# A change to a kernel

A Trainium2 kernel in raw Bass. Each change is traced through the code before it is run; then its result is given, and at the end why.

## The inputs

The reference program's inputs, by name, type and shape:

~~~text
x: float32 [1024, 768]
src: int32 [16384]
dst: int32 [16384]
L0_gnn_W1: float32 [768, 6144]
L0_gnn_a_src1: float32 [8, 768]
L0_gnn_a_dst1: float32 [8, 768]
L0_gnn_b1: float32 [6144]
L0_gnn_W2: float32 [6144, 768]
L0_gnn_a_src2: float32 [1, 768]
L0_gnn_a_dst2: float32 [1, 768]
L0_gnn_b2: float32 [768]
L1_gnn_W: float32 [768, 768]
L1_gnn_b: float32 [768]
~~~

## The kernel

This version passes the check below. Parts that the changes do not touch are left out, as marked.

~~~python
from contextlib import ExitStack
import concourse.bass as bass
from concourse import mybir
P = 128
F32 = mybir.dt.float32
F32R = mybir.dt.float32r
F16 = mybir.dt.float16
BF16 = mybir.dt.bfloat16
I32 = mybir.dt.int32
U16 = mybir.dt.uint16
ALU = mybir.AluOpType
ACT = mybir.ActivationFunctionType
SLOPE = 0.2
EPS_DEN = 1e-16
EPS_LN = 1e-5
FAR = -1e38
XS = 1024.0
DIGIT = 4096
START = 16
def f32(ap):
    return ap.bitcast(F32)
class Sems:
    def __init__(self, nc, ctx):
        self.nc, self.ctx = nc, ctx
    def __call__(self, name):
        return self.ctx.enter_context(self.nc.semaphore(name))
def layer_one(nc, env):
# ... lines 28 to 30 left out
    N, D = x.shape
    E = src.shape[0]
    H = a_s1.shape[0]
    NT, KT = N // P, D // P
    HALF = N // 2
    DT = HALF // P
    CH = E // P
    CG = DIGIT // P
    NG = CH // CG
    RING = 8
    S = START
    assert CH == CG * NG and 2 * KT * H == CG * (NG - 1) and NT == 8 and KT == 6 and CG == 32
    with ExitStack() as ctx:
        def sb(name, shape, dt):
            return ctx.enter_context(nc.sbuf_tensor(name, shape, dt))
        sem = Sems(nc, ctx)
        ps = ctx.enter_context(nc.psum_tensor("ps", [P, 8, 512], F32))
        h2ps = ps[:, 0:6, :]
        bank = [ps[:, 6, :], ps[:, 7, :]]
        xh = sb("xh", [P, NT, D], F16)
        xl = sb("xl", [P, NT, D], F16)
        lc = sb("lc", [P, NT, 2 * H], F32)
        lc02 = sb("lc02", [P, NT, 2 * H], F32)
        b1c = sb("b1c", [P, H * KT], F32)
        ident = sb("ident", [P, P], F32)
        ident_b = sb("ident_b", [P, P], BF16)
        ta = sb("ta", [P, 2, HALF], F32)
        tb = sb("tb", [P, 2, HALF], F32)
        psums = sb("p_sums", [P, 2, HALF], F32)
        rden = sb("rden", [P, HALF], F32)
        as_row = sb("as_row", [P, N], F32)
        junk = sb("junk_m", [P, 2, N], BF16)
        top = sb("top", [P, 4, DT], F32)
        ab = [sb(f"ab{i}", [P, 2, DT], F32) for i in range(2)]
        b1u = [sb(f"b1u{i}", [P, KT], F32) for i in range(2)]
        psum_high = sb("p_sums_high", [P, HALF], F32R)
        psum_low = sb("p_sums_low", [P, HALF], F32R)
        ones = sb("ones", [P, P], F32R)
        ones16 = sb("ones16", [P, P], F16)
        V = sb("V", [P, KT, 2 * H], F32)
        work = env["work"]
        zt, ut, et = (work[:, 2 * i:2 * i + 2, :] for i in range(3))
        with ExitStack() as counting:
            def early(name, shape, dt):
                return counting.enter_context(nc.sbuf_tensor(name, shape, dt))
# ... lines 76 to 99 left out
        ab_rows = [sb(f"ab_rows{i}", [P, 2, HALF], F32) for i in range(2)]
        def flat(ap):
            letters = "abcd"[:len(ap.shape) - 1]
            return ap.rearrange(f"p {' '.join(letters)} -> p ({' '.join(letters)})") if len(letters) > 1 else ap
# ... lines 104 to 115 left out
        def xT(k):
            return xT_front[:, k, :] if k < 4 else xT_back[:, k - 4, :]
# ... lines 118 to 148 left out
        s_lc = sem("logit_columns_kept")
# ... lines 150 to 155 left out
        m_first = sem("first_rows_ready")
        m_fkept = sem("first_rows_kept")
# ... lines 158 to 168 left out
        m_abr = [sem(f"ab_rows_loaded{i}") for i in range(2)]
        m_b1 = sem("b1_columns_taken")
        m_terms = sem("exponent_terms_made")
        m_expo = sem("exponents_made")
        m_exp = sem("exponentials_made")
        m_p = sem("weights_made")
        m_ph = sem("weights_high")
        m_pl = sem("weights_low")
        m_sum = sem("weights_summed")
# ... lines 178 to 205 left out
        FIRST_ACT = {0: CG, 1: 14, 2: 8, 3: CG}
        AHEAD = NT // 2
        def by_act(c):
            return c % CG >= FIRST_ACT[c // CG]
        def made_by(c, act):
            return sum(by_act(i) == act for i in range(c + 1))
        def counter(eng, u0):
            cache = {}
            def at(j, per, n):
                if isinstance(u0, int):
                    return (u0 + j) * per + n + S
                if per not in cache:
                    cache[per] = eng.snap(u0 * per)
                return cache[per] + (j * per + n + S)
            return at
        def reg(eng, v):
            return v if isinstance(v, int) else eng.snap(v)
        def slots_free(eng, c):
            if c >= RING:
                g, j = divmod(c - RING, CG)
                if j == CG - 1:
                    eng.wait_ge(s_bank, NT * (g + 1))
                else:
                    eng.wait_ge(s_used, (CG - 1) * g + j + 1)
        def load_stats(sp, v):
            hv, fv = (reg(sp, n) for n in (v % H, (v // H) % 2))
            sp.wait_ge(m_top, v * DT + S)
            sp.sem_inc(m_sp, 1)
            sp.dma_start(as_row[:], logit_rows[bass.ds(hv, 1), :].to_broadcast([P, N])).then_inc(m_as, 16)
            sp.dma_start(mask[:], mask_dram[bass.ds(fv, 1), :, :, :]).then_inc(m_mask, 16)
        def spread(sp, v, par):
            sp.wait_ge(m_ab, v + (1 + S))
            sp.sem_inc(m_sp, 1)
            sp.wait_ge(m_terms, v * NT + (S - NT))
            sp.sem_inc(m_sp, 1)
            sp.dma_start(ab_dram[par].rearrange("a (t p) -> p a t", p=P), ab[par][:],
                         allow_slow_non_contiguous=True).then_inc(m_abs, 16)
            sp.wait_ge(m_abs, v * 16 + (16 + S))
            sp.sem_inc(m_sp, 1)
            sp.dma_start(ab_rows[par][:], ab_dram[par].partition_broadcast(P)).then_inc(m_abr[par], 16)
        W1_AT = {0: 0, 1: 1, 7: 2, 8: 3, 9: 4, 10: 5}
        W2_AT = {0: 0, 7: 1, 9: 2, 10: 3, 11: 4, 12: 5}
        P_AT = {2: 0, 3: 1, 4: 2, 5: 3, 8: 4, 9: 5, 10: 6, 11: 7}
        USUAL = (W1_AT, W2_AT, P_AT, 12, 13, 6, 7)
        FIRST = ({6: 2, 8: 3, 9: 4, 10: 5}, {7: 0, 8: 1, 9: 2, 10: 3, 11: 4, 12: 5},
                 {6: 0, 7: 1, 8: 2, 9: 3, 10: 4, 11: 5, 12: 6, 13: 7}, 14, 15, None, None)
        SECOND = (W1_AT, W2_AT, {4: 0, 5: 1, 6: 2, 7: 3, 8: 4, 9: 5, 10: 6, 11: 7}, 12, 13, 13, 13)
        def plan(u):
            if isinstance(u, int) and u < 2:
                return (FIRST, SECOND)[u]
            return USUAL
        def load_w1(sp, u, at, j, i):
            head = reg(sp, u % H)
            c = reg(sp, head * KT + (i + 2)) if i < KT - 2 else reg(sp, reg(sp, (u + 1) % H) * KT + (i + 2 - KT))
            sp.wait_ge(m_w1l, at(j, KT, i + 1))
            sp.sem_inc(m_sp, 1)
            sp.dma_start(w1r[:, i % 2, :, :], W1v[:, :, bass.ds(c, 1), :]).then_inc(m_w1[i % 2], 16)
        def load_w2(sp, u, at, j, i):
            head = reg(sp, u % H)
            c = reg(sp, head * KT + (i + 2)) if i < KT - 2 else reg(sp, reg(sp, (u + 1) % H) * KT + (i + 2 - KT))
            sp.wait_ge(m_w2l, at(j, KT, i + 1))
            sp.sem_inc(m_sp, 1)
            sp.dma_start(w2r[:, i % 2, :], W2v[:, bass.ds(c, 1), :]).then_inc(m_w2[i % 2], 16)
# ... lines 269 to 295 left out
        def _(sp):
# ... lines 297 to 340 left out
            sp.wait_ge(m_mask, 16 * (2 * H + 2) + S)
            sp.wait_ge(m_abr[0], 16 * (H + 1) + S)
            for i in range(2):
                sp.wait_ge(m_w1[i], 16 * (KT * H + 1) + S)
                sp.wait_ge(m_w2[i], 16 * (KT * H + 1) + S)
        @block.gpsimd
        def _(pool):
            pool.memset(half_col, 0.5 - 0.75 / DIGIT).then_inc(s_const, 1)
            pool.iota(iota[:], pattern=[[1, N]], base=0, channel_multiplier=0,
                      allow_small_or_imprecise_dtypes=True).then_inc(s_const, 1)
            pool.memset(ident[:], 0.0).then_inc(s_const, 1)
            pool.wait_ge(s_const, 3)
            pool.affine_select(out=ident[:], in_=ident[:], compare_op=ALU.not_equal, fill=1.0, base=0,
                               pattern=[[-1, P]], channel_multiplier=1).then_inc(s_const, 1)
            pool.wait_ge(s_const, 4)
            pool.tensor_copy(ident_b[:], ident[:]).then_inc(s_const, 1)
            pool.memset(ones_raw, 1.0).then_inc(s_const, 1)
            pool.memset(ones16[:], 1.0).then_inc(s_const, 1)
        def low_digit(dve, g, b):
            dve.wait_ge(s_high, NT * g + b + 1)
            if g == 0:
                out, high = ct[:, b, 0:HALF], ct[:, b, HALF:N]
            else:
                out, high = digits[:, b, 0:HALF], digits[:, b, HALF:N]
                if g >= 2:
                    dve.wait_ge(s_add, NT * (g - 2) + b + 1)
            dve.scalar_tensor_tensor(out=out, in0=high, scalar=float(DIGIT), in1=ps[:, b, :], op0=ALU.mult,
                                     op1=ALU.add).then_inc(s_low, 1)
        def add_counts(dve, g, b, part):
            dve.wait_ge(s_low, NT * g + b + 1)
            if g >= 2:
                dve.wait_ge(s_add, NT * (g - 2) + b + 1)
            return dve.tensor_tensor(ct[:, b, part], ct[:, b, part], digits[:, b, part], ALU.add)
        def add_second_half(dve, b):
            dve.wait_ge(s_high, NT * (NG - 1) + b + 1)
            add_counts(dve, NG - 1, b, slice(HALF, N)).then_inc(s_addhi, 1)
        def averages(dve, n):
            if n == 0:
                dve.wait_ge(s_xsum, NT)
                dve.tensor_scalar(stat[:, 1, :], stat[:, 0, :], -1.0 / D, None, ALU.mult).then_inc(s_stat, 1)
                return
            if n == 1:
# ... lines 383 to 399 left out
        def w_sum(dve, q):
            h, r = divmod(q, 2 * KT)
            k, sd = divmod(r, 2)
            if r == 0:
                dve.wait_ge(s_a[h % 2], 32 * (h // 2 + 1))
            if sd == 0:
                dve.wait_ge(s_w[k], 16 * (h + 1))
            if q >= 2:
                dve.wait_ge(s_v, q - 1)
            dve.tensor_tensor_reduce(v_junk[:, q % 2, :], wv[:, k, :], arow[:, h % 2, sd, :], 1.0, 0.0, ALU.mult,
                                     ALU.add, V[:, k, sd * H + h:sd * H + h + 1]).then_inc(s_v, 1)
        def count_edges(dve):
            dve.wait_ge(s_edges, 32)
            dve.tensor_copy(edge_f[:, 0, :], edge_i[:, 0, :]).then_inc(s_prep, 1)
            dve.tensor_scalar(dst_low, edge_i[:, 1, :], HALF - 1, None, ALU.bitwise_and).then_inc(s_prep, 1)
            dve.wait_ge(s_prep, 1)
            dve.tensor_scalar(edge_i[:, 0, :], edge_i[:, 1, :], HALF.bit_length() - 1, None,
# ... lines 417 to 419 left out
            dve.tensor_scalar(edge_f[:, 2, :], edge_i[:, 0, :], -float(DIGIT + 1), 1.0, ALU.mult,
                              ALU.add).then_inc(s_prep, 1)
            dve.wait_ge(s_const, 2)
            dve.wait_ge(s_prep, 5)
            def one_hots(c):
                slots_free(dve, c)
                if by_act(c):
                    dve.tensor_scalar(src_hot[:, c % RING, :], iota[:], edge_f[:, 0, c:c + 1], edge_f[:, 6, c:c + 1],
                                      ALU.is_equal, ALU.mult).then_inc(s_src, 1)
                else:
                    dve.tensor_scalar(src_hot[:, c % RING, :], iota[:], edge_f[:, 0, c:c + 1], None,
                                      ALU.is_equal).then_inc(s_src, 1)
                    dve.tensor_scalar(dst_hot[:, c % RING, :], iota[:, 0:HALF], edge_f[:, 1, c:c + 1],
                                      edge_f[:, 2, c:c + 1], ALU.is_equal, ALU.mult).then_inc(s_dst_v, 1)
            for c in range(CH):
# ... lines 435 to 444 left out
                if g == 0:
                    if j == 3:
                        dve.tensor_scalar(edge_f[:, 3, :], edge_f[:, 1, :], -1.0, None, ALU.mult).then_inc(s_prep, 1)
                        dve.tensor_scalar(edge_f[:, 4, :], edge_i[:, 0, :], float(DIGIT - 1), 1.0, ALU.mult,
                                          ALU.add).then_inc(s_prep, 1)
                    elif j == 4:
                        dve.tensor_scalar(edge_f[:, 5, :], edge_i[:, 0, :], -float(DIGIT - 1), -1.0, ALU.mult,
                                          ALU.add).then_inc(s_prep, 1)
                        dve.tensor_scalar(edge_f[:, 6, :], edge_i[:, 0, :], -2.0, 1.0, ALU.mult,
                                          ALU.add).then_inc(s_prep, 1)
                    elif j == 5:
                        dve.wait_ge(s_prep, 9)
# ... lines 457 to 476 left out
        def maximum(dve, v, t, mask_t, as_row):
            dve.wait_ge(m_top, v * DT + (t - 1 + S))
            dve.sem_inc(m_turn, 1)
            dve.tensor_tensor_reduce(junk[:, t % 2, :], mask_t, as_row, 1.0, FAR, ALU.add, ALU.max,
                                     top[:, 0, t:t + 1]).then_inc(m_top, 1)
        def maxima_ab(dve, v, par):
            hv, tv = (reg(dve, n) for n in (v % H, ((v // H) % 2) * DT))
            ad = lc[:, bass.ds(tv, DT), bass.ds(hv + H, 1)].rearrange("p t o -> p (t o)")
            dve.wait_ge(m_top, v * DT + (DT + S))
            dve.tensor_tensor(top[:, 1, :], top[:, 0, :], ad, ALU.add).then_inc(m_small, 1)
            dve.wait_ge(m_small, v * 2 + (1 + S))
            dve.scalar_tensor_tensor(out=top[:, 2, :], in0=top[:, 1, :], scalar=SLOPE, in1=top[:, 1, :],
                                     op0=ALU.mult, op1=ALU.max).then_inc(m_small, 1)
            dve.wait_ge(m_small, v * 2 + (2 + S))
            dve.wait_ge(m_abs, v * 16 + S)
            dve.tensor_tensor(ab[par][:, 0, :], ad, top[:, 2, :], ALU.subtract)
            dve.scalar_tensor_tensor(out=ab[par][:, 1, :], in0=ad, scalar=SLOPE, in1=top[:, 2, :],
                                     op0=ALU.mult, op1=ALU.subtract).then_inc(m_ab, 1)
        def maxima(dve, v, par):
            dve.wait_ge(m_as, v * 16 + (16 + S))
            dve.wait_ge(m_mask, v * 16 + (16 + S))
            dve.wait_ge(m_ab, v + S)
            for t in range(DT):
                maximum(dve, v, t, mask[:, t, :], as_row[:])
            maxima_ab(dve, v, par)
        def slot(x, s, first):
            if first and s % 3 == 2:
                return work[:, 0 if x is ta else 1, :]
            return x[:, s % (3 if first else 2), :]
        def exponent_terms(dve, at, j, s, par, hv, first=False):
            rows = [ab_rows[par][:, a, :] for a in range(2)]
            second = isinstance(hv, int) and hv == 1
            if first:
                if s == 0:
                    rows = [bank[1], bank[0]]
                    dve.wait_ge(m_first, 1)
                else:
                    dve.wait_ge(m_fkept, 2)
            elif second:
                if s == 0:
                    dve.wait_ge(m_fkept, 4)
            elif s == 0:
                dve.wait_ge(m_abr[par], at(j, 8, 8 if par else 16))
            ring = 3 if first else 2
            if s >= ring or not first:
                dve.wait_ge(m_p, at(j, NT, s + 1 - ring))
            dve.tensor_scalar(slot(ta, s, first), rows[0], lc[:, s, bass.ds(hv, 1)], 0.0, ALU.add, ALU.min)
            if s >= ring or not first:
                dve.wait_ge(m_pl, at(j, NT, s + 1 - ring))
            if not first:
                dve.wait_ge(m_sum, at(j, NT - 1, 0 if s < 2 else max(1, s - 2)))
            elif s == 0:
                dve.wait_ge(m_first, 2)
            dve.tensor_scalar(slot(tb, s, first), rows[1], lc02[:, s, bass.ds(hv, 1)], 0.0, ALU.add,
                              ALU.min).then_inc(m_terms, 1)
        def exponent(dve, at, j, s, first=False):
            a, b = slot(ta, s, first), slot(tb, s, first)
            dve.wait_ge(m_terms, at(j, NT, s + 1))
            dve.tensor_tensor(a, a, b, ALU.max).then_inc(m_expo, 1)
        def weights(dve, at, j, s, tv, first=False):
            dve.wait_ge(m_exp, at(j, NT, s + 1))
            dve.tensor_tensor(slot(tb, s, first), slot(ta, s, first), ct[:, s, bass.ds(tv, HALF)],
                              ALU.mult).then_inc(m_p, 1)
        def weights_summed(dve, at, j, s, par):
            if s == 0:
                return
            dve.wait_ge(m_p, at(j, NT, s + 1))
            if s == 1:
                dve.wait_ge(m_sumlow, at(j, 1, -1))
                before = tb[:, 0, :]
            else:
                dve.wait_ge(m_sum, at(j, NT - 1, s - 1))
                before = psums[:, par, :]
            dve.tensor_tensor(psums[:, par, :], before, tb[:, s % 2, :], ALU.add).then_inc(m_sum, 1)
        def weights_low(dve, at, j, s, par, first=False):
            dve.wait_ge(m_ph, at(j, NT, s + 1))
            dve.tensor_tensor(pl[par][:, s, :], slot(tb, s, first), ph[par][:, s, :], ALU.subtract)\
                .then_inc(m_pl, 1)
        def sum_low(dve, at, j, par):
            dve.wait_ge(m_sumhigh, at(j, 1, 1))
            dve.wait_ge(m_den, at(j, 1, 0))
            dve.tensor_tensor(psum_low[:], psums[:, par, :], f32(psum_high[:]), ALU.subtract)\
                .then_inc(m_sumlow, 1)
        def z_scaled(dve, at, j, k, source):
            dve.wait_ge(m_z, at(j, KT, k + 1))
            if k < 2:
                dve.wait_ge(m_zl, at(j, KT, 0))
                dve.wait_ge(m_rden, at(j, 1, 1))
            else:
                dve.wait_ge(m_zl, at(j, KT, k - 1))
            dve.tensor_tensor(zt[:, k % 2, :], source, rden[:], ALU.mult).then_inc(m_zt, 1)
        def z_low(dve, at, j, k):
            dve.wait_ge(m_zh, at(j, KT, k + 1))
            dve.tensor_tensor(zl[:, k, :], zt[:, k % 2, :], f32(zh[:, k, :]), ALU.subtract).then_inc(m_zl, 1)
        def w1_low(dve, at, j, i):
            dve.wait_ge(m_w1h, at(j, KT, i + 1))
            dve.tensor_tensor(w1l[:, i % 2, :, :], w1r[:, i % 2, :, :], f32(w1h[:, i % 2, :, :]),
                              ALU.subtract).then_inc(m_w1l, 1)
        def w2_low(dve, at, j, i):
            dve.wait_ge(m_w2h, at(j, KT, i + 1))
            dve.tensor_tensor(w2l[:, i % 2, :], w2r[:, i % 2, :], f32(w2h[:, i % 2, :]),
                              ALU.subtract).then_inc(m_w2l, 1)
        def h_negative(dve, at, j, i):
            dve.wait_ge(m_u, at(j, KT, i + 1))
            dve.wait_ge(m_hl, at(j, KT, i - 1))
            dve.tensor_scalar(et[:, i % 2, :], ut[:, i % 2, :], 0.0, None, ALU.min).then_inc(m_neg, 1)
        def h_elu(dve, at, j, i):
            dve.wait_ge(m_eexp, at(j, KT, i + 1))
            dve.scalar_tensor_tensor(out=et[:, i % 2, :], in0=et[:, i % 2, :], scalar=-1.0, in1=ut[:, i % 2, :],
                                     op0=ALU.add, op1=ALU.max).then_inc(m_elu, 1)
        def h_low(dve, at, j, i):
            dve.wait_ge(m_hh, at(j, KT, i + 1))
            dve.tensor_tensor(hl[:, i % 3, :], et[:, i % 2, :], f32(hh[:, i % 3, :]), ALU.subtract).then_inc(m_hl, 1)
        def first_weights(dve):
            at = counter(dve, 0)
            dve.wait_ge(s_mp, 1)
            dve.wait_ge(m_as, 16 + S)
            for t in range(DT):
                maximum(dve, 0, t, ps[:, t, :].bitcast(BF16), as_row[:])
            dve.wait_ge(s_lc, 3)
            maxima_ab(dve, 0, 0)
            for i in range(2):
                w1_low(dve, at, 0, i)
            for s in range(NT + 2):
                if s < NT:
                    exponent_terms(dve, at, 0, s, 0, 0, first=True)
                    exponent(dve, at, 0, s, first=True)
                if 1 <= s <= NT:
                    weights(dve, at, 0, s - 1, 0, first=True)
                    add_second_half(dve, s - 1)
                if s >= 2:
                    weights_low(dve, at, 0, s - 2, 0, first=True)
                if s in (3, 5, 7, 9):
                    if s == 3:
                        dve.wait_ge(m_as, 32 + S)
                        dve.wait_ge(m_mkept, DT)
                        dve.wait_ge(m_ab, 1 + S)
                    maximum(dve, 1, (s - 3) // 2, mask[:, (s - 3) // 2, :], as_row[:])
            maxima_ab(dve, 1, 1)
        def dve_pair(dve, u0):
            at = counter(dve, u0)
            for j in range(2):
# ... lines 619 to 625 left out
                for t in range(last + 1):
# ... lines 627 to 641 left out
                        dve.wait_ge(m_deneps, at(j, 1, 1))
                        dve.reciprocal(rden[:], rden[:]).then_inc(m_rden, 1)
                        dve.wait_ge(m_u, at(j, KT, -KT))
                        dve.tensor_copy(b1u[j][:], b1c[:, bass.ds(reg(dve, reg(dve, (u0 + j) % H) * KT), KT)])\
                            .then_inc(m_b1, 1)
                    if 0 <= k < KT and not first:
                        if k == 0:
                            dve.wait_ge(m_store, reg(dve, u // H) * 16 + S)
                        z_scaled(dve, at, j, k, bank[(k + 1) % 2])
                    if 0 <= i < KT:
                        h_negative(dve, at, j, i)
                    if t in w1_at and s is None:
                        w1_low(dve, at, j, w1_at[t])
                    if low is not None:
                        weights_low(dve, at, j + 1, low, par)
                    if s is not None:
                        exponent_terms(dve, at, j + 1, s, par, hv)
                    if 0 <= i < KT:
                        h_elu(dve, at, j, i)
                    if s is not None:
                        exponent(dve, at, j + 1, s)
                    if 0 <= k < KT and not first:
                        z_low(dve, at, j, k)
                    if 0 <= i < KT:
                        h_low(dve, at, j, i)
                    if t in w1_at and s is not None:
                        w1_low(dve, at, j, w1_at[t])
                    if s is not None:
                        weights(dve, at, j + 1, s, tv)
                        weights_summed(dve, at, j + 1, s, par)
                    if t in w2_at:
                        w2_low(dve, at, j, w2_at[t])
# ... lines 674 to 705 left out
        def high_digit(act, g, b):
            act.wait_ge(s_bank, NT * g + b + 1)
            if g >= 2:
                act.wait_ge(s_add, NT * (g - 2) + b + 1)
            out = ct[:, b, HALF:N] if g == 0 else digits[:, b, HALF:N]
            act.activation(out, ps[:, b, :], ACT.Relu, scale=-1.0 / DIGIT, bias=half_col).then_inc(s_high, 1)
        def square_of(act, n, c):
            if n >= 2:
                act.wait_ge(s_dst_a, n - 1)
            act.activation(square[:, n % 2, :], iota[:, 0:HALF], ACT.Square, bias=edge_f[:, 3, c:c + 1])\
                .then_inc(s_sq, 1)
        def target_hot(act, n, c):
            act.wait_ge(s_sq, n + 1)
            slots_free(act, c)
            act.activation(dst_hot[:, c % RING, :], square[:, n % 2, :], ACT.Relu, scale=edge_f[:, 5, c:c + 1],
                           bias=edge_f[:, 4, c:c + 1]).then_inc(s_dst_a, 1)
        def scalar_hots(act, g):
            chunks = [c for c in range(g * CG, (g + 1) * CG) if by_act(c)]
            n0 = made_by(g * CG - 1, True)
            square_of(act, n0, chunks[0])
            for i, c in enumerate(chunks):
                if i + 1 < len(chunks):
                    square_of(act, n0 + i + 1, chunks[i + 1])
                target_hot(act, n0 + i, c)
        def keep_turned_x(act, units):
            for i in units:
                k, nh = i // 2, i % 2
                act.wait_ge(s_xTp, i + 1)
                act.activation(xT(k)[:, nh * 512:(nh + 1) * 512], ps[:, i % 6, :], ACT.Copy).then_inc(s_xT, 1)
        def count_scalar(act):
            act.wait_ge(s_const, 7)
            act.activation(ones[:], ones_raw, ACT.Copy).then_inc(s_const, 1)
            act.wait_ge(s_x, 16)
            for t in range(NT):
# ... lines 740 to 742 left out
            for n in range(NT + 1):
                if n < NT:
                    act.activation(xt[:, n, :], xt[:, n, :], ACT.Identity, bias=stat[:, 1, n:n + 1]).then_inc(s_xc, 1)
                if n >= 1:
                    act.wait_ge(s_xc, n)
# ... lines 748 to 754 left out
            for n in range(NT + 1):
                if n < NT:
                    act.activation(xt[:, n, :], xt[:, n, :], ACT.Relu, scale=stat[:, 8, n:n + 1]).then_inc(s_xr, 1)
                if n >= 1:
                    act.wait_ge(s_xr, n)
                    act.activation(xh[:, n - 1, :], xt[:, n - 1, :], ACT.Copy).then_inc(s_xhi, 1)
            act.wait_ge(s_prep, 9)
            scalar_hots(act, 1)
# ... lines 763 to 768 left out
            keep_turned_x(act, range(6, 12))
            for nh in range(2):
                act.wait_ge(s_lrp, nh + 1)
                act.activation(lrow[:, nh * 512:(nh + 1) * 512], ps[0:2 * H, 6 + nh, :], ACT.Copy, scale=1.0 / XS)\
                    .then_inc(s_lr, 1)
            for b in range(NT):
                high_digit(act, 3, b)
            at = counter(act, 0)
            for i in range(2):
                w1_high(act, at, 0, i)
            act.wait_ge(s_lcp, 1)
            columns = ps[:, 6, 0:NT * 2 * H]
            act.activation(lc[:].rearrange("p t c -> p (t c)"), columns, ACT.Copy).then_inc(s_lc, 1)
            act.activation(lc02[:].rearrange("p t c -> p (t c)"), columns, ACT.Copy, scale=SLOPE).then_inc(s_lc, 1)
            act.activation(b1c[:], ps[:, 6, P:P + H * KT], ACT.Copy).then_inc(s_lc, 1)
            act.activation(rden[:, HALF - 1:HALF], ident[:, 0:1], ACT.Exp)
        def exponential(act, at, j, s, first=False):
            act.wait_ge(m_expo, at(j, NT, s + 1))
            act.activation(slot(ta, s, first), slot(ta, s, first), ACT.Exp).then_inc(m_exp, 1)
        def weights_high(act, at, j, s, par, first=False):
            act.wait_ge(m_p, at(j, NT, s + 1))
            if s == 0:
                act.wait_ge(m_z, at(j, KT, -KT))
            act.activation(ph[par][:, s, :], slot(tb, s, first), ACT.Copy).then_inc(m_ph, 1)
        def sum_high(act, at, j, par):
            act.wait_ge(m_sum, at(j, NT - 1, NT - 1))
            act.wait_ge(m_den, at(j, 1, 0))
            act.activation(psum_high[:], psums[:, par, :], ACT.Copy).then_inc(m_sumhigh, 1)
        def z_high(act, at, j, k):
            act.wait_ge(m_zt, at(j, KT, k + 1))
            if k == 0:
                act.wait_ge(m_h, at(j, KT, 0))
            act.activation(zh[:, k, :], zt[:, k % 2, :], ACT.Copy).then_inc(m_zh, 1)
        def w1_high(act, at, j, i):
            act.wait_ge(m_w1[i % 2], at(j, 8 * KT, 16 * (i // 2 + 1)))
            act.wait_ge(m_h, at(j, KT, i - 1))
            act.activation(w1h[:, i % 2, :, :], w1r[:, i % 2, :, :], ACT.Copy).then_inc(m_w1h, 1)
        def w2_high(act, at, j, i):
            act.wait_ge(m_w2[i % 2], at(j, 8 * KT, 16 * (i // 2 + 1)))
            act.wait_ge(m_o, at(j, KT, i - 1))
            act.activation(w2h[:, i % 2, :], w2r[:, i % 2, :], ACT.Copy).then_inc(m_w2h, 1)
        def h_biased(act, at, j, i):
            act.wait_ge(m_h, at(j, KT, i + 1))
            if i == 0:
                act.wait_ge(m_b1, at(j, 1, 1))
            act.wait_ge(m_elu, at(j, KT, i - 1))
            act.activation(ut[:, i % 2, :], bank[(i + 1) % 2], ACT.Identity, bias=b1u[j][:, i:i + 1])\
                .then_inc(m_u, 1)
        def h_exp(act, at, j, i):
            act.wait_ge(m_neg, at(j, KT, i + 1))
            act.activation(et[:, i % 2, :], et[:, i % 2, :], ACT.Exp).then_inc(m_eexp, 1)
        def h_high(act, at, j, i, first):
            act.wait_ge(m_elu, at(j, KT, i + 1))
            if first and i == 0:
                act.wait_ge(s_mst, 32)
            act.wait_ge(m_o, at(j, KT, i - 2))
            act.activation(hh[:, i % 3, :], et[:, i % 2, :], ACT.Copy).then_inc(m_hh, 1)
        def first_scalar(act):
            at = counter(act, 0)
            for t in range(DT):
                act.wait_ge(m_top, t + 1 + S)
                act.activation(mask[:, t, :], ps[:, t, :].bitcast(BF16), ACT.Copy).then_inc(m_mkept, 1)
            act.wait_ge(m_terms, 1 + S)
            for a in range(2):
                act.activation(ab_rows[0][:, a, :], bank[1 - a], ACT.Copy).then_inc(m_fkept, 1)
            for s in range(NT + 2):
                if s < NT:
# ... lines 836 to 841 left out
            for a in range(2):
                act.wait_ge(m_first, a + 3)
                act.activation(ab_rows[1][:, a, :], bank[1], ACT.Copy).then_inc(m_fkept, 1)
            def keep_second_mask(t):
                act.wait_ge(s_mp2, t + 1)
                act.activation(mask1[:, t, :], bank[1].bitcast(BF16), ACT.Copy, scale=-FAR, bias=FAR)\
                    .then_inc(s_mk2, 1)
            for t in range(DT - 1):
                keep_second_mask(t)
            z_high(act, at, 0, 0)
            keep_second_mask(DT - 1)
            for k in range(1, KT):
                z_high(act, at, 0, k)
        def act_pair(act, u0):
            at = counter(act, u0)
            for j in range(2):
                u = reg(act, u0 + j)
                w1_at, w2_at, p_at, sum_at, last, max_at, spread_at = plan(u)
                par = (j + 1) % 2
                first = isinstance(u, int) and u == 0
                for t in range(last + 1):
                    k, i, s = t - 1, t - 7, p_at.get(t)
                    if 0 <= i < KT:
                        h_biased(act, at, j, i)
                    if t in w1_at:
                        w1_high(act, at, j, w1_at[t])
                    if 0 <= k < KT and not first:
                        z_high(act, at, j, k)
                    if 0 <= i < KT:
                        h_exp(act, at, j, i)
                    if t in w2_at:
                        w2_high(act, at, j, w2_at[t])
                    if 0 <= i < KT:
                        h_high(act, at, j, i, isinstance(u, int) and u == 0)
                    if s is not None:
                        exponential(act, at, j + 1, s)
                    if s is not None:
                        weights_high(act, at, j + 1, s, par)
# ... lines 880 to 882 left out
        def _(act):
# ... lines 884 to 890 left out
            for half in range(2):
# ... lines 892 to 897 left out
                for b in range(3):
                    act.activation(work[:, b, :], h2ps[:, b, :], ACT.Copy).then_inc(m_keep, 1)
        def hots_ready(pe, c):
            pe.wait_ge(s_src, c + 1)
            pe.wait_ge(s_dst_v, made_by(c, False))
            if made_by(c, True):
                pe.wait_ge(s_dst_a, made_by(c, True))
        def turn_x(pe, units):
            for i in units:
                k, nh = i // 2, i % 2
                pe.wait_ge(s_low, NT * (1 + i // 6) + i % 6 + 1)
                for q in range(4):
                    mm = pe.transpose(ps[:, i % 6, q * P:(q + 1) * P], xt[:, 4 * nh + q, k * P:(k + 1) * P], ident[:])
                mm.then_inc(s_xTp, 1)
        def logits(pe):
            pe.wait_ge(s_v, 2 * KT * H)
            pe.wait_ge(s_low, NT * 3)
            for k in range(KT):
                for nh in range(2):
                    pe.wait_ge(s_xT, 2 * k + nh + 1)
                    mm = pe.matmul(ps[0:2 * H, 6 + nh, :], V[:, k, :], xT(k)[:, nh * 512:(nh + 1) * 512],
                                   start=(k == 0), stop=(k == KT - 1))
                    if k == KT - 1:
                        mm.then_inc(s_lrp, 1)
        def count_products(pe, g):
            last = 4 if g < NG - 1 else RING
            steps = [(0, 1), *((j,) for j in range(2, CG - last)), tuple(range(CG - last, CG))]
            for step in steps:
                for b in range(NT):
# ... lines 927 to 932 left out
                    for j in step:
# ... lines 934 to 940 left out
                        elif b == NT - 1:
                            mm.then_inc(s_used, 1)
        def to_row(pe, out, columns):
            for t in range(DT):
                mm = pe.matmul(out[:, t * P:(t + 1) * P], columns[:, t:t + 1].to_broadcast([P, P]), ident[:],
                               start=True, stop=True)
            mm.then_inc(m_first, 1)
        def turn_near(pe, s):
            pe.wait_ge(s_near, max(s + 1, DT))
            for t in range(DT):
                mm = pe.transpose(ps[:, t, :].bitcast(BF16)[:, s * P:(s + 1) * P], near[:, s, t * P:(t + 1) * P],
                                  ident_b[:])
            if s == NT - 1:
                mm.then_inc(s_mp, 1)
        def first_rows(pe):
# ... lines 956 to 964 left out
            to_row(pe, bank[1], ab[0][:, 0, :])
            pe.wait_ge(s_lc, 3)
            to_row(pe, bank[0], ab[0][:, 1, :])
        def first_z(pe):
            def part(s, k, terms, start, stop):
                kk = slice(k * P, (k + 1) * P)
                for n, (a, b) in enumerate(terms):
                    mm = pe.matmul(ps[:, k, :], a[:, s, kk], b[:, s, :], start=start and n == 0,
                                   stop=stop and n == len(terms) - 1)
                return mm
            pe.wait_ge(m_mkept, DT)
            pe.wait_ge(m_fkept, 2)
            pe.wait_ge(s_xlo, NT)
            for s in range(NT - 2):
# ... lines 979 to 981 left out
                pe.matmul(bank[0], ones16[:], ph[0][:, s, :], start=(s == 0), stop=False)
                pe.wait_ge(m_pl, s + 1 + S)
                for k in range(KT):
                    part(s, k, ((xh, pl[0]),), False, False)
                pe.matmul(bank[0], ones16[:], pl[0][:, s, :], start=False, stop=False)
            pe.wait_ge(m_ab, 2 + S)
            to_row(pe, bank[1], ab[1][:, 0, :])
            pe.wait_ge(m_pl, NT + S)
            for s in (NT - 2, NT - 1):
                for n, p in enumerate((ph[0], pl[0])):
                    mm = pe.matmul(bank[0], ones16[:], p[:, s, :], start=False, stop=(s == NT - 1 and n == 1))
            mm.then_inc(m_den, 1)
            for k in range(KT):
# ... lines 995 to 997 left out
                if k == 0:
                    pe.wait_ge(m_fkept, 3)
                    to_row(pe, bank[1], ab[1][:, 1, :])
                elif k <= DT:
                    pe.wait_ge(s_near2, NT)
                    if k == 1:
                        pe.wait_ge(m_fkept, 4)
                    else:
                        pe.wait_ge(s_mk2, k - 1)
# ... lines 1007 to 1010 left out
        def z_tile(pe, at, j, k):
# ... lines 1012 to 1017 left out
            for s in range(NT):
                if k == 0:
                    pe.wait_ge(m_pl, at(j, NT, s + 1))
                kk = slice(k * P, (k + 1) * P)
                for n, (a, b) in enumerate(((xh, ph), (xh, pl), (xl, ph))):
                    mm = pe.matmul(bank[(k + 1) % 2], a[:, s, kk], b[j][:, s, :], start=(s == 0 and n == 0),
                                   stop=(s == NT - 1 and n == 2))
            mm.then_inc(m_z, 1)
        def h_tile(pe, at, j, i, first=False):
            pe.wait_ge(m_w1l, at(j, KT, i + 1))
            if first and i < 2:
# ... lines 1029 to 1056 left out
        def pe_pair(pe, u0, half, opening=False):
# ... lines 1058 to 1098 left out
def largest_neighbour(dve, env, t):
    small, mask, junk, as_row = (env[k] for k in ("small2", "mask2", "junk2", "as_row2"))
    return dve.tensor_tensor_reduce(junk[:, t % 2, :], mask[:, t % mask.shape[1], :], as_row, 1.0, FAR, ALU.add,
                                    ALU.max, small[:, 0, t:t + 1])
def score_maxima(dve, env, hf, steps, done):
    small, lc2, ab2 = env["small2"], env["lc2"], env["ab2"]
    HT = ab2.shape[2] // 2
    c = slice(hf * HT, (hf + 1) * HT)
    dve.tensor_tensor(small[:, 1, c], small[:, 0, c], lc2[:, 1, c], ALU.add).then_inc(steps, 1)
    dve.wait_ge(steps, done + 1)
    dve.scalar_tensor_tensor(out=small[:, 2, c], in0=small[:, 1, c], scalar=SLOPE, in1=small[:, 1, c],
                             op0=ALU.mult, op1=ALU.max).then_inc(steps, 1)
    dve.wait_ge(steps, done + 2)
    dve.tensor_tensor(ab2[:, 0, c], lc2[:, 1, c], small[:, 2, c], ALU.subtract).then_inc(steps, 1)
    dve.scalar_tensor_tensor(out=ab2[:, 1, c], in0=lc2[:, 1, c], scalar=SLOPE, in1=small[:, 2, c],
                             op0=ALU.mult, op1=ALU.subtract).then_inc(steps, 1)
def second_logits(nc, env):
    h2_dram, mask_dram, arow = (env[k] for k in ("h2_dram", "mask_dram", "a2_rows"))
    hh, hl, lc2, ab_rows, xt, work = (env[k] for k in ("h2h", "h2l", "lc2", "ab_rows2", "xt2", "work"))
    ab2, mask, junk, as_row, b2row = (env[k] for k in ("ab2", "mask2", "junk2", "as_row2", "b2_row"))
    ident, ones, zeros = (env[k] for k in ("ident2", "ones2", "zeros2"))
    NT, N = ab_rows.shape[2] // P, ab_rows.shape[2]
    D = xt.shape[2]
    HT, HALF = NT // 2, N // 2
    with ExitStack() as ctx:
        def sb(name, shape, dt):
            return ctx.enter_context(nc.sbuf_tensor(name, shape, dt))
        sem = Sems(nc, ctx)
        ps = ctx.enter_context(nc.psum_tensor("l2_ps", [P, 4, 512], F32))
# ... lines 1128 to 1141 left out
        TILES = [*range(HT, NT), *range(HT)]
        def raw(t):
            half = hraw[:].rearrange("p t d -> p (t d)") if t < HT else work[:].rearrange("p b c -> p (b c)")
            return half[:, t % HT * D:(t % HT + 1) * D]
        @block.sync
        def _(sp):
            sp.dma_start(hraw[:].rearrange("p t d -> p (t d)"), h2_dram.rearrange("p b c -> p (b c)"))\
                .then_inc(t_h, 16)
            sp.dma_start(b2row[:], env["b2"].partition_broadcast(P)).then_inc(t_b2, 16)
            sp.dma_start(mask[:], mask_dram[0]).then_inc(t_mask, 16)
            sp.dma_start(xt[:], env["x"].rearrange("(t p) d -> p t d", p=P)).then_inc(t_x, 16)
# ... lines 1153 to 1204 left out
            def to_rows(out, columns):
                for t in range(HT):
                    mm = pe.matmul(out[:, t * P:(t + 1) * P], columns[:, t:t + 1].to_broadcast([P, P]), ident[:],
                                   start=True, stop=True)
                return mm
# ... lines 1210 to 1216 left out
def second_attention(nc, env):
    ct, chi, clo, hh, hl, lc2, ab_rows = (env[k] for k in ("ct", "chi", "clo", "h2h", "h2l", "lc2", "ab_rows2"))
# ... lines 1219 to 1221 left out
    NT, N = ct.shape[1], ct.shape[2]
    D = xt.shape[2]
    HT, HALF = NT // 2, N // 2
    with ExitStack() as ctx:
        def sb(name, shape, dt):
            return ctx.enter_context(nc.sbuf_tensor(name, shape, dt))
        sem = Sems(nc, ctx)
        ps = ctx.enter_context(nc.psum_tensor("a2_ps", [P, 8, 512], F32))
# ... lines 1230 to 1232 left out
        ta, tb = work[:, 0:3, :], work[:, 3:6, :]
# ... lines 1234 to 1259 left out
        def halves(hf):
            return slice(hf * HALF, (hf + 1) * HALF)
        @block.sync
        def _(sp):
            sp.dma_start(mask[:], mask_dram[1]).then_inc(t_mask, 16)
            sp.wait_ge(t_small, 4)
            for a in range(2):
                sp.dma_start(ab_dram[0, a].rearrange("(t p) -> p t", p=P), ab2[:, a, HT:NT],
                             allow_slow_non_contiguous=True).then_inc(t_abs, 16)
            sp.wait_ge(t_abs, 32)
            sp.dma_start(ab_rows[:, :, HALF:N], ab_dram[0].partition_broadcast(P)).then_inc(t_abr, 16)
        @block.gpsimd
        def _(pool):
            for n in range(2 * NT):
                hf, s = divmod(n, NT)
                pool.wait_ge(t_ph, n + 1)
                pool.tensor_tensor(pl[hf][:, s, :], tb[:, n % 3, :], f32(ph[hf][:, s, :]), ALU.subtract)\
                    .then_inc(t_pl, 1)
            for s in range(NT):
                pool.wait_ge(t_cf, s + 1)
                diag = cf[:, s % 2, s * P:(s + 1) * P]
                pool.tensor_tensor(diag, diag, ident[:], ALU.add).then_inc(t_loop, 1)
# ... lines 1282 to 1296 left out
            def weights(n):
                hf, s = divmod(n, NT)
                dve.wait_ge(t_exp, n + 1)
                dve.tensor_tensor(tb[:, n % 3, :], ta[:, n % 3, :], ct[:, s, halves(hf)], ALU.mult).then_inc(t_p, 1)
# ... lines 1301 to 1318 left out
            def counts_low(s):
                dve.wait_ge(t_ch, s + 1)
                dve.wait_ge(t_p, NT + s + 1)
                dve.tensor_tensor(clo[:, s, :], cf[:, s % 2, :], chi[:, s, :], ALU.subtract).then_inc(t_cl, 1)
            def x_biased(t):
                dve.tensor_tensor(xt[:, t, :], xt[:, t, :], b2row[:], ALU.add).then_inc(t_xb, 1)
# ... lines 1325 to 1374 left out
            def counts_float(s):
                if s >= 2:
                    act.wait_ge(t_cl, s - 1)
                act.activation(cf[:, s % 2, :], ct[:, s, :], ACT.Copy).then_inc(t_cf, 1)
            def counts_high(s):
                act.wait_ge(t_loop, s + 1)
                act.activation(chi[:, s, :], cf[:, s % 2, :], ACT.Copy).then_inc(t_ch, 1)
# ... lines 1382 to 1398 left out
            def products(t, s, parts=(0, 1, 2)):
                dd = slice(t % HT * P, (t % HT + 1) * P)
                for n in parts:
                    a, b = ((ph, hh), (ph, hl), (pl, hh))[n]
                    for c, (lo, hi) in enumerate(((0, 384), (384, D + 2))):
                        mm = pe.matmul(ps[:, 2 * (t % 4) + c, 0:hi - lo], a[t // HT][:, s, dd], b[:, s, lo:hi],
                                       start=(s == 0 and n == 0), stop=(s == NT - 1 and n == 2))
                if s == NT - 1 and 2 in parts:
                    mm.then_inc(t_o, 1)
# ... lines 1408 to 1431 left out
def convolution(nc, env):
    Wg, bg, out = env["Wg"], env["bg"], env["out"]
    chi, clo, xt, mv, root, dinv, work = (env[k] for k in ("chi", "clo", "xt2", "mv2", "root2", "dinv", "work"))
    NT, N = chi.shape[1], chi.shape[2]
    D = Wg.shape[1]
    KT = D // P
    HALF = N // 2
    HT = NT // 2
    with ExitStack() as ctx:
        def sb(name, shape, dt):
            return ctx.enter_context(nc.sbuf_tensor(name, shape, dt))
        sem = Sems(nc, ctx)
        ps = ctx.enter_context(nc.psum_tensor("g_ps", [P, 8, 512], F32))
# ... lines 1445 to 1472 left out
        def _(sp):
            for k in range(2):
                sp.dma_start(wr[:, k, :], Wg[k * P:(k + 1) * P, :]).then_inc(g_w[k], 16)
            sp.dma_start(bgrow[:], bg.partition_broadcast(P)).then_inc(g_b, 16)
            for k in range(2, KT):
                sp.wait_ge(g_wl, k - 1)
                sp.dma_start(wr[:, k % 2, :], Wg[k * P:(k + 1) * P, :]).then_inc(g_w[k % 2], 16)
            for t in range(NT):
                sp.wait_ge(g_y, 2 * t + 2)
                sp.dma_start(out[t * P:(t + 1) * P, :], xt[:, t, :]).then_inc(g_out, 16)
            sp.wait_ge(g_out, 16 * NT)
        @block.gpsimd
        def _(pool):
            pool.wait_ge(g_b, 16)
            for t in range(NT):
                pool.wait_ge(g_xc, t + 1)
                pool.tensor_tensor(xt[:, t, :], xt[:, t, :], bgrow[:], ALU.add).then_inc(g_xb, 1)
        @block.vector
        def _(dve):
            def x_scaled(s):
                if s >= 2:
                    dve.wait_ge(g_xl, s - 1)
                dve.tensor_scalar(xs[:, s % 2, :], xt[:, s, :], mv[:, s, 0:1], root[:, 5, s:s + 1], ALU.subtract,
                                  ALU.mult).then_inc(g_xc, 1)
                dve.wait_ge(g_xc, s + 1)
                dve.tensor_scalar(xs[:, s % 2, :], xs[:, s % 2, :], 0.0, dinv[:, 0, s:s + 1], ALU.max,
                                  ALU.mult).then_inc(g_xs, 1)
            def x_low(s):
                dve.wait_ge(g_xh, s + 1)
                dve.tensor_tensor(xl[:, s, :], xs[:, s % 2, :], xh[:, s, :], ALU.subtract).then_inc(g_xl, 1)
            def z_low(n):
                hf, k = divmod(n, KT)
                dve.wait_ge(g_zh, n + 1)
                dve.tensor_tensor(zl[:, k, hf * HALF:(hf + 1) * HALF], zt[:, n % 2, :],
                                  f32(zh[:, k, hf * HALF:(hf + 1) * HALF]), ALU.subtract).then_inc(g_zl, 1)
# ... lines 1508 to 1532 left out
        def _(act):
            for s in range(NT):
                act.wait_ge(g_xs, s + 1)
                act.activation(xh[:, s, :], xs[:, s % 2, :], ACT.Copy).then_inc(g_xh, 1)
            for k in range(KT):
                act.wait_ge(g_w[k % 2], 16 * (k // 2 + 1))
                act.activation(wh[:, k, :], wr[:, k % 2, :], ACT.Copy).then_inc(g_wh, 1)
            for n in range(2 * KT):
                hf, k = divmod(n, KT)
                act.wait_ge(g_zt, n + 1)
                act.activation(zh[:, k, hf * HALF:(hf + 1) * HALF], zt[:, n % 2, :], ACT.Copy).then_inc(g_zh, 1)
        @block.tensor
        def _(pe):
            def products(hf, k, s, bank, parts=(0, 1, 2)):
                for i in parts:
                    a, b = ((xh, chi), (xh, clo), (xl, chi))[i]
                    mm = pe.matmul(ps[:, bank, :], a[:, s, k * P:(k + 1) * P], b[:, s, hf * HALF:(hf + 1) * HALF],
                                   start=(s == 0 and i == 0), stop=(s == NT - 1 and i == 2))
                if s == NT - 1 and 2 in parts:
                    mm.then_inc(g_z, 1)
# ... lines 1553 to 1578 left out
def build(nc, x, src, dst, W1, a_s1, a_d1, b1, W2, a_s2, a_d2, b2, Wg, bg, out):
    N, D = x.shape
    H = a_s1.shape[0]
    NT, KT, HALF = N // P, D // P, N // 2
    env = dict(x=x, src=src, dst=dst, W1=W1, a_s1=a_s1, a_d1=a_d1, b1=b1, W2=W2, a_s2=a_s2, a_d2=a_d2,
               b2=b2, Wg=Wg, bg=bg, out=out)
    for name, shape, dt in (("logit_rows", (H, N), F32), ("mask_dram", (2, P, NT // 2, N), BF16),
                            ("ab_dram", (2, 2, HALF), F32), ("h2_dram", (P, 6, 512), F32)):
        env[name] = nc.dram_tensor(name, shape, dt).ap()
    def buffers(ctx, *wanted):
        for name, shape, dt in wanted:
            env[name] = ctx.enter_context(nc.sbuf_tensor(name, shape, dt))
# ... lines 1591 to 1610 left out
_INS = ['x', 'src', 'dst', 'L0_gnn_W1', 'L0_gnn_a_src1', 'L0_gnn_a_dst1', 'L0_gnn_b1', 'L0_gnn_W2',
        'L0_gnn_a_src2', 'L0_gnn_a_dst2', 'L0_gnn_b2', 'L1_gnn_W', 'L1_gnn_b']
def kernel(**inputs):
# ... lines 1614 to 1619 left out
    for name in _INS:
        a = _np.ascontiguousarray(inputs[name])
        arrays[f"in_{name}_dram"] = a
        args.append(nc.dram_tensor(f"in_{name}_dram", a.shape, _mybir.dt.from_np(a.dtype), kind="ExternalInput").ap())
    out = nc.dram_tensor("out_0_dram", arrays["in_x_dram"].shape, F32, kind="ExternalOutput").ap()
# ... lines 1625 to 1628 left out
~~~

## The check

Each version is built for the chip and then run in the instruction-level simulator with its race detector on. The run must end, and the outputs must be finite and agree with the reference within bounds. A version can fail by a data race, a semaphore race, a deadlock, NaN or inf, wrong values, a read of memory that it has not written, or a refusal by the build. The simulator fills memory that was never written with NaN and refuses most reads of bytes that still belong to an earlier tile.

## Change 1, to the kernel above

~~~diff
--- before.py
+++ after.py
@@ -51,6 +51,8 @@
         xl = sb("xl", [P, NT, D], F16)
         lc = sb("lc", [P, NT, 2 * H], F32)
         lc02 = sb("lc02", [P, NT, 2 * H], F32)
+        lcn = sb("lc_negated", [P, NT, H], F32)
+        lcn02 = sb("lc02_negated", [P, NT, H], F32)
         b1c = sb("b1c", [P, H * KT], F32)
         ident = sb("ident", [P, P], F32)
         ident_b = sb("ident_b", [P, P], BF16)
@@ -503,36 +505,27 @@
             if first and s % 3 == 2:
                 return work[:, 0 if x is ta else 1, :]
             return x[:, s % (3 if first else 2), :]
-        def exponent_terms(dve, at, j, s, par, hv, first=False):
+        def first_terms(dve, at, j, s, par, hv):
             rows = [ab_rows[par][:, a, :] for a in range(2)]
-            second = isinstance(hv, int) and hv == 1
-            if first:
-                if s == 0:
-                    rows = [bank[1], bank[0]]
-                    dve.wait_ge(m_first, 1)
-                else:
-                    dve.wait_ge(m_fkept, 2)
-            elif second:
-                if s == 0:
-                    dve.wait_ge(m_fkept, 4)
-            elif s == 0:
-                dve.wait_ge(m_abr[par], at(j, 8, 8 if par else 16))
-            ring = 3 if first else 2
-            if s >= ring or not first:
+            if s == 0:
+                rows = [bank[1], bank[0]]
+                dve.wait_ge(m_first, 1)
+            else:
+                dve.wait_ge(m_fkept, 2)
+            ring = 3
+            if s >= ring:
                 dve.wait_ge(m_p, at(j, NT, s + 1 - ring))
-            dve.tensor_scalar(slot(ta, s, first), rows[0], lc[:, s, bass.ds(hv, 1)], 0.0, ALU.add, ALU.min)
-            if s >= ring or not first:
+            dve.tensor_scalar(slot(ta, s, True), rows[0], lc[:, s, bass.ds(hv, 1)], 0.0, ALU.add, ALU.min)
+            if s >= ring:
                 dve.wait_ge(m_pl, at(j, NT, s + 1 - ring))
-            if not first:
-                dve.wait_ge(m_sum, at(j, NT - 1, 0 if s < 2 else max(1, s - 2)))
-            elif s == 0:
+            if s == 0:
                 dve.wait_ge(m_first, 2)
-            dve.tensor_scalar(slot(tb, s, first), rows[1], lc02[:, s, bass.ds(hv, 1)], 0.0, ALU.add,
+            dve.tensor_scalar(slot(tb, s, True), rows[1], lc02[:, s, bass.ds(hv, 1)], 0.0, ALU.add,
                               ALU.min).then_inc(m_terms, 1)
         def exponent(dve, at, j, s, first=False):
             a, b = slot(ta, s, first), slot(tb, s, first)
             dve.wait_ge(m_terms, at(j, NT, s + 1))
-            dve.tensor_tensor(a, a, b, ALU.max).then_inc(m_expo, 1)
+            dve.tensor_tensor(a, a, b, ALU.max if first else ALU.min).then_inc(m_expo, 1)
         def weights(dve, at, j, s, tv, first=False):
             dve.wait_ge(m_exp, at(j, NT, s + 1))
             dve.tensor_tensor(slot(tb, s, first), slot(ta, s, first), ct[:, s, bass.ds(tv, HALF)],
@@ -599,7 +592,7 @@
                 w1_low(dve, at, 0, i)
             for s in range(NT + 2):
                 if s < NT:
-                    exponent_terms(dve, at, 0, s, 0, 0, first=True)
+                    first_terms(dve, at, 0, s, 0, 0)
                     exponent(dve, at, 0, s, first=True)
                 if 1 <= s <= NT:
                     weights(dve, at, 0, s - 1, 0, first=True)
@@ -654,8 +647,6 @@
                         w1_low(dve, at, j, w1_at[t])
                     if low is not None:
                         weights_low(dve, at, j + 1, low, par)
-                    if s is not None:
-                        exponent_terms(dve, at, j + 1, s, par, hv)
                     if 0 <= i < KT:
                         h_elu(dve, at, j, i)
                     if s is not None:
@@ -781,10 +772,28 @@
             act.activation(lc[:].rearrange("p t c -> p (t c)"), columns, ACT.Copy).then_inc(s_lc, 1)
             act.activation(lc02[:].rearrange("p t c -> p (t c)"), columns, ACT.Copy, scale=SLOPE).then_inc(s_lc, 1)
             act.activation(b1c[:], ps[:, 6, P:P + H * KT], ACT.Copy).then_inc(s_lc, 1)
+            act.wait_ge(s_lc, 3)
+            sources = lc[:, :, 0:H]
+            act.activation(lcn[:], sources, ACT.Copy, scale=-1.0).then_inc(s_lc, 1)
+            act.activation(lcn02[:], sources, ACT.Copy, scale=-SLOPE).then_inc(s_lc, 1)
             act.activation(rden[:, HALF - 1:HALF], ident[:, 0:1], ACT.Exp)
+        def negated_terms(act, at, j, s, par, hv):
+            if isinstance(hv, int) and hv == 1:
+                if s == 0:
+                    act.wait_ge(m_fkept, 4)
+            elif s == 0:
+                act.wait_ge(m_abr[par], at(j, 8, 8 if par else 16))
+            act.wait_ge(m_p, at(j, NT, s - 1))
+            act.activation(ta[:, s % 2, :], ab_rows[par][:, 0, :], ACT.Relu, scale=-1.0,
+                           bias=lcn[:, s, bass.ds(hv, 1)])
+            act.wait_ge(m_pl, at(j, NT, s - 1))
+            act.wait_ge(m_sum, at(j, NT - 1, 0 if s < 2 else max(1, s - 2)))
+            act.activation(tb[:, s % 2, :], ab_rows[par][:, 1, :], ACT.Relu, scale=-1.0,
+                           bias=lcn02[:, s, bass.ds(hv, 1)]).then_inc(m_terms, 1)
         def exponential(act, at, j, s, first=False):
             act.wait_ge(m_expo, at(j, NT, s + 1))
-            act.activation(slot(ta, s, first), slot(ta, s, first), ACT.Exp).then_inc(m_exp, 1)
+            act.activation(slot(ta, s, first), slot(ta, s, first), ACT.Exp, scale=1.0 if first else -1.0)\
+                .then_inc(m_exp, 1)
         def weights_high(act, at, j, s, par, first=False):
             act.wait_ge(m_p, at(j, NT, s + 1))
             if s == 0:
@@ -859,8 +868,11 @@
                 w1_at, w2_at, p_at, sum_at, last, max_at, spread_at = plan(u)
                 par = (j + 1) % 2
                 first = isinstance(u, int) and u == 0
+                hv = reg(act, reg(act, u0 + (j + 1)) % H)
                 for t in range(last + 1):
                     k, i, s = t - 1, t - 7, p_at.get(t)
+                    if s is not None:
+                        negated_terms(act, at, j + 1, s, par, hv)
                     if 0 <= i < KT:
                         h_biased(act, at, j, i)
                     if t in w1_at:
~~~

### Trace

**Step 1. Hunks in order.**
- Two F32 SBUF buffers, `lcn` and `lcn02`, of `[P, NT, H]` each.
- `exponent_terms` becomes `first_terms` (unit 0 only). `exponent` uses `ALU.min` when not first.
- `first_weights` calls `first_terms`.
- The DVE pair loses its terms call.
- `count_scalar` waits `s_lc` 3, then writes `lcn` and `lcn02` and raises `s_lc` to 4 and 5.
- New ACT `negated_terms` writes `ta` and `tb`, waits `m_fkept`, `m_abr`, `m_p`, `m_pl` and `m_sum`, and increments `m_terms`.
- `exponential` gets scale -1.0 when not first.
- `act_pair` takes `hv` and calls `negated_terms` at the head of a tick.

**Step 2. Shapes and arithmetic.** The assert `2 * KT * H == CG * (NG - 1)`, with CH/CG = NG and `FIRST_ACT` naming four groups, gives 12H = 96, so H = 8. Each new buffer is 8 * 8 * 4 = 256 bytes per partition, 512 in all; the whole total cannot be formed from the printed lines. The old term was min(row + lc, 0). The new one is Relu(-row - lc) = -min(row + lc, 0). The min of two negated terms is minus their max, and `ACT.Exp` with scale -1.0 restores the exponent. `lcn02` comes from `lc` with scale -0.2, the negative of `lc02`. The slice `lc[:, :, 0:H]` is the source part, since `maxima_ab` reads targets at `hv + H`.

**Step 3. Unit 0 and mixed signs.** `exponent(..., first=True)` keeps max over unnegated terms. The first scalar loop is partly left out; its `exponential` call needed `first=True` already for the three-slot ring, because s = 2 lives in `work`. The same flag selects scale 1.0. Pair calls pass no flag on either engine, so the signs agree.

**Step 4. Who writes `lcn` before its first read?** ACT writes it after `act.wait_ge(s_lc, 3)`, which covers the same-engine read of `lc`. No printed wait asks for `s_lc` 5, and the Trainium skill's vector and scalar engine text ("The DRAIN you can't avoid") warns that program order alone does not make a same-engine read-after-write safe. A covering wait or an explicit drain is therefore needed. ScalarE's queue is strict FIFO, and later ACT work in `first_scalar` increments `m_mkept` and `m_fkept`. DVE passes `dve.wait_ge(m_mkept, DT)` before `maximum(dve, 1, ...)`, and `maxima_ab(dve, 1, 1)` raises `m_ab`. PE waits `m_ab` 2 + S, raises `m_first`, and ACT waits `m_first` 3. Several ACT instructions with observed completions lie between write and read. Unit 1 also waits `m_p` 7 + S, whose increments follow `m_exp` from ACT.

**Step 5. Slot reuse of `ta`.** For s = 0 in unit 1, `at(1, 8, -1)` = 7 + S. Unit 0 used `ta[0]` last at s = 6 (6 % 3 = 0), whose weights bring `m_p` to 7. For s = 1 the value is 8 + S, covering s = 7 on slot 1. A middle trip, s = 4, waits for 3 weights in that unit; the last reader of slot 0 was `weights` of s = 2, the third. For s = 7 the wait is 6, covering s = 5. The exponent write and the Exp write lie upstream of those `m_p` values.

**Step 6. Slot reuse of `tb`.** Readers of the weights in it are `weights_high` (ACT), `weights_low` (DVE) and `weights_summed` (DVE). `m_pl` with s - 1 covers low of s - 2, which itself waited `m_ph`. `m_sum` at s = 2 asks for 1, the sum that reads `tb[:, 0, :]` as `before`; at s = 7 it asks for 5, the sum of tile 5. At s = 0 or 1 it asks for all seven of the previous unit. Unit 0's share of `m_sum` is raised in lines left out; the target equals the old DVE target. DVE `weights` overwrites `tb` only after `m_terms`, `m_expo` and `m_exp`, so the waits removed from DVE are inherited through `m_terms`.

**Step 7. Is the uncounted `ta` write visible to DVE?** Only the second activation carries `then_inc(m_terms, 1)`. It follows the first on a strict FIFO engine; its completion is taken to cover the earlier one, the pattern `maxima_ab` uses with `m_ab`. FIFO is stated for the queue, so this is an inference, though the two activations are alike in length and adjacent.

**Step 8. `m_terms` with two producers.** DVE makes counts 1 to 8, ACT the rest. ACT's ninth follows `m_fkept` 4, which follows `m_first` 4, PE after `m_ab` 2 + S, and DVE's `maxima_ab(dve, 1, 1)`, issued after every first term and after waits on them. The increments are ordered, and no wait can be met by the wrong engine.

**Step 9. `ab_rows`.** Unit 1 reads `ab_rows[1]`, written by ACT with `m_fkept` 3 and 4, and waits 4. Later units wait `m_abr[par]`: unit 2 wants 16 + 16 + S, unit 3 wants 24 + 8 + S, as before. `spread` for v waits `m_terms` (v - 1) * 8 + S, the end of unit v - 2, the last reader of that parity. The counter now follows the ACT reads, so the DMA cannot overwrite early. `at` with `per` 8 shares the NT snapshot.

**Step 10. Can the head-of-tick placement deadlock?** At usual t = 8, s = 4, i = 1, ACT waits weights 2, low 2 and sum 2 before `h_biased(1)`. DVE's `weights` and `weights_summed` of s = 2 ran at t = 4. The definition of `low` is left out. A two-tick lag would matter at t = 9 (s = 5 needs low 3): low 3 would run at t = 7, harmless. At t = 10, s = 6 needs low 4; a two-tick lag puts it at DVE tick 10 behind `h_negative(3)`, which needs ACT's `h_biased(3)` behind `negated_terms`: a cycle. With a one-tick lag low 4 runs at t = 9, and all waits point to earlier ticks. `weights_high` of s ends ACT's tick and `weights_low` comes early in DVE's, which suits one tick. The printed lines do not settle it.

**Step 11. Does ACT's `m_abr` wait block its own producer?** Usual spread for the unit after next is issued at t = 7 after maxima at t = 6, well before the next unit's t = 2. Unit 2's maxima and spread placement is left out; the old DVE stood at the same wait, so the maxima precede it there.

**Step 12. Operand rules.** The inputs and outputs are fp32 in SBUF, and the bias is `[P, 1]` per partition, which the activation accepts. The offset is a register value, where the old biases were static; `b1u` copies a dynamic slice first. The Trainium skill does not say that a register offset is barred for a bias. `hv` = (u0 + j + 1) % 8 stays within 0 to 7, including the extra trailing unit.

**Step 13. Weighing.** No certain fault appears. The remaining risks are the hidden `low` lag (deadlock) and the register-offset bias (refusal). The riskiest new access is ACT's write of `tb[:, s % 2, :]`, closed by `act.wait_ge(m_pl, at(j, NT, s - 1))` and the `m_sum` wait. The forecast is a pass.

Verdict before the run: it passes the check (chance of passing: 77 in 100).

### Result

The version passed the check. It also gave the right result on a Trainium2 chip.

## Why change 1 passed

A near version failed with a data race:

~~~text
PsumBankConflict: PSUM bank conflict (core 0): PE WRITE(ps) and the earlier Activation READ(ps) both use PSUM bank 6, partitions 0-31, and nothing orders them: the earlier instruction is Activation instruction #180 and engine PE is only synchronized with Activation instructions through #178.
Prior Instruction I-4177 : ACT Activation out=[dt.float32@lc02_negated_set:[[64, 128], [1, 64]]] in=[dt.float32@ps_set+3072:[[4096, 128], [16, 8], [1, 8]], 0, -0.2, 0] func=ActivationFunctionType.Copy  update:S[logit_columns_kept]++1
[cut]
~~~

From that version to this one:

~~~diff
--- before.py
+++ after.py
@@ -773,5 +773,6 @@
             act.activation(lc02[:].rearrange("p t c -> p (t c)"), columns, ACT.Copy, scale=SLOPE).then_inc(s_lc, 1)
             act.activation(b1c[:], ps[:, 6, P:P + H * KT], ACT.Copy).then_inc(s_lc, 1)
-            sources = columns.rearrange("p (t c) -> p t c", t=NT)[:, :, 0:H]
+            act.wait_ge(s_lc, 3)
+            sources = lc[:, :, 0:H]
             act.activation(lcn[:], sources, ACT.Copy, scale=-1.0).then_inc(s_lc, 1)
             act.activation(lcn02[:], sources, ACT.Copy, scale=-SLOPE).then_inc(s_lc, 1)
~~~

The easiest place to break was the source of the two negated copies. `columns` is `ps[:, 6, 0:NT * 2 * H]`, and `bank[0]` is `ps[:, 6, :]`. In `first_rows`, PE passes `pe.wait_ge(s_lc, 3)` and then runs `to_row(pe, bank[0], ab[0][:, 1, :])`, which writes that bank. Count 3 covers `lc`, `lc02` and `b1c`, and nothing later.

The near version read `columns` for `lcn` and `lcn02`, whose increments are the fourth and fifth. The message names ACT Activation #180, with scale -0.2, output `lc02_negated` and input `ps` bank 6, while PE is synchronized only through #178. By the printed order, #178 is likely the `b1c` copy. The PE writer is not named; `to_row` into `bank[0]` is likely.

Here `sources = lc[:, :, 0:H]` lies in SBUF, so the last of these bank 6 reads is again count 3. `act.wait_ge(s_lc, 3)` orders ACT's new reads of `lc` behind its own write.

The deciding count comes from the code, and the missing order from the message. The PSUM page adds that two engines that access one bank and quadrant at the same time collide on the chip, whichever columns they use.

The trace in hindsight. The forecast was right. Step 4 came nearest: it credited `act.wait_ge(s_lc, 3)` with the read of `lc` and followed the order that carries `lcn` to unit 1. It did not ask whether the new copies touch bank 6 after PE's release at count 3, so the risk that the near version met was left unexamined.

Steps 5 and 6 recount correctly: 7 + S for s = 0, 8 + S for s = 1, and sums 1 and 5 for s = 2 and 7.

Step 10 rested on the unseen `low`; the pass rules out the two-tick lag whose cycle it drew. Steps 3, 6 and 11 leaned partly on left-out lines, and step 7 on an inference. The pass also settles the register-offset bias of step 12.

To carry over. When a change adds reads of a PSUM tile after existing evacuations, find the count at which PE is released to rewrite that bank. Reads past that count need PE's rewrite ordered after them, for example by raising it, or, as here, they can take the data from the SBUF copy after a wait on that copy's own increment.
